# A change to a kernel

A Trainium2 kernel in raw Bass. Each change is traced through the code before it is run; then its result is given, and at the end why.

## The inputs

From the reference program:

~~~python
kernel_name = 'mk_xattn_seq_d2_seqx_r4_0f86f0'
~~~

The reference program's inputs, by name, type and shape:

~~~text
x: float32 [4, 512, 512]
ctx_2048: float32 [4, 64, 512]
mask_BxS2_bf1: bool [4, 64]
mask_BxS2_ik0: int32 [4, 64]
L0_xattn_ln1_w: float32 [512]
L0_xattn_ln1_b: float32 [512]
L0_xattn_q_w: float32 [512, 512]
L0_xattn_q_b: float32 [512]
L0_xattn_k_w: float32 [512, 512]
L0_xattn_k_b: float32 [512]
L0_xattn_v_w: float32 [512, 512]
L0_xattn_v_b: float32 [512]
L0_xattn_cproj_w: float32 [512, 512]
L0_xattn_cproj_b: float32 [512]
L0_xattn_ln2_w: float32 [512]
L0_xattn_ln2_b: float32 [512]
L0_xattn_fc_w: float32 [512, 2048]
L0_xattn_fc_b: float32 [2048]
L0_xattn_proj_w: float32 [2048, 512]
L0_xattn_proj_b: float32 [512]
L1_xattn_q_w: float32 [512, 512]
L1_xattn_q_b: float32 [512]
L1_xattn_kv_w: float32 [512, 1024]
L1_xattn_kv_b: float32 [1024]
L1_xattn_out_w: float32 [512, 512]
L1_xattn_out_b: float32 [512]
L1_xattn_postnorm_w: float32 [512]
L1_xattn_mlp_w1: float32 [512, 2048]
L1_xattn_mlp_b1: float32 [2048]
L1_xattn_mlp_w2: float32 [2048, 512]
L1_xattn_mlp_b2: float32 [512]
~~~

## The kernel

This version passes the check below. Parts that the changes do not touch are left out, as marked.

~~~python
from contextlib import ExitStack
import concourse.bass as bass
from concourse import mybir
F32 = mybir.dt.float32
F32R = mybir.dt.float32r
U8 = mybir.dt.uint8
I32 = mybir.dt.int32
ACT = mybir.ActivationFunctionType
ALU = mybir.AluOpType
AX_X = mybir.AxisListType.X
ds = bass.ds
P = 128
B, S, D = 4, 512, 512
C = 64
H, HD = 16, 32
INNER = 4 * D
KT = D // P
TT = S // P
HG = P // HD
G = H // HG
NK = S + C
ROWMASK, ROWMAX = 3 * HD, 3 * HD + 1
VW = 2 * HD + 2
BIG = 2.0 ** 126
PRING = 5
NGRP = INNER // D
NCH = D // P
FC1_BANK = (0, 1, 2, 0)
HALF = TT // 2
PAIRS = HG // 2
ONE = 1
class Layer:
    def __init__(self, index, mlp_units, att_units):
        self.index = index
        self.units = att_units
        self.before = mlp_units
NU_MLP = 2 * KT * NGRP
LAYERS = [Layer(0, 0, 0), Layer(1, NU_MLP, 6 * KT)]
STEPS = [(j, t) for j in range(HG) for t in range(TT + 1)]
# ... lines 40 to 47 stand in the diff
def max_items(c, i, last):
    if last and c == G - 1:
        return []
    if i < SHIFT:
        return [(c, NSTEP - SHIFT + i)]
    if last and c == G - 2:
        return [(c + 1, 2 * (i - SHIFT) + m) for m in range(2)] if i < TURN else []
    return [(c + 1, i - SHIFT)]
def max_turns(c, last):
    if last and c == G - 1:
        return {}
    if last and c == G - 2:
        return {SHIFT: (c, 1), (SHIFT + TURN) // 2: (c + 1, 0), TURN: (c + 1, 1)}
    return {SHIFT: (c, 1), TURN: (c + 1, 0)}
def turn_name(c, pair):
    return f"R{c}{pair}" if c < G else "nR00"
def fillers(c, last):
    if c < 2:
        names = (f"Q{c + 2}", f"K{c + 2}", f"KC{c + 2}")
# ... lines 67 to 76 stand in the diff
    for c in range(G):
        turn = [(i + 0.5, 1, turn_name(*of)) for i, of in max_turns(c, last).items()]
        out += [u for _, _, u in sorted(fillers(c, last) + turn)]
    out += [f"B{k}" for k in range(KT)] if last else ["nV0", "nV1", "B0", "nV2", "B1", "nV3", "B2", "nV4", "B3"]
    return out + [f"O{t}" for t in range(TT)]
FIRST = ([f"nT{k}" for k in range(KT)] + ["nC", "nQ0", "nK0", "nKC0", "nQ1", "nK1", "nKC1"]
         + [f"nV{t}" for t in range(TT - 1)] + ["nR00"] + [f"nV{t}" for t in range(TT - 1, TT + 1)])
def first_max(t, part):
    at = 2 * t + part
    if t == TT - 1:
        return range(10 + 2 * part, min(12 + 2 * part, NSTEP - SHIFT))
    return range((10 * at + 5) // 6, (10 * at + 15) // 6)
BODIES1 = {False: results(False), True: results(True)}
FIRST0 = ["C", "T0", "K0", "T1", "K1", "T2", "T3", "Q0", "Q1"]
def results0(first, last):
    p = (lambda *ts: []) if first else (lambda *ts: [f"pO{t}" for t in ts])
    n = (lambda *us: []) if last else (lambda *us: [f"n{u}" for u in us])
    out = ["Q2", "V"] + p(0) + ["Q3"]
    out += n("C") + p(1) + n("T0", "K0", "T1", "K1", "T2")
    out += p(2) + n("T3") + p(3) + n("Q0")
    out += n("Q1")
    return out + ([f"O{t}" for t in range(TT)] if last else [])
FRONT, BODY, REAR = "front", "body", "rear"
UNITS0 = {FRONT: results0(True, False), BODY: results0(False, False), REAR: results0(False, True)}
USES0 = len(UNITS0[BODY])
BEGIN0 = {FRONT: len(FIRST0), BODY: len(FIRST0) + len(UNITS0[FRONT]) - USES0}
BEGIN0[REAR] = BEGIN0[BODY]
def use0(u, kind=None):
    return FIRST0.index(u) if kind is None else BEGIN0[kind] + UNITS0[kind].index(u)
def since(b, per, n):
    return b * per + ((max(n, 0) if isinstance(b, int) and b == 0 else n) + ONE)
def split_by_act(names):
    return [u for u in names if u.lstrip("n")[0] not in "RBO"]
USES, SPLITS = len(BODIES1[False]), len(split_by_act(BODIES1[False]))
def use1(u, last=False, first=False):
    return FIRST.index(u) if first else len(FIRST) + BODIES1[last].index(u)
def split1(u, last=False, first=False):
    return split_by_act(FIRST).index(u) if first else \
        len(split_by_act(FIRST)) + split_by_act(BODIES1[last]).index(u)
def hi_by_act(i):
    return True
def lo_by_pool(i):
    j, t = STEPS[i % NSTEP]
    return t in (1, 3) or (t == TT and j % 2 == 0)
def hi_count(i):
    return sum(not hi_by_act(m) for m in range(i + 1))
def lo_count(i):
    return sum(lo_by_pool(m) == lo_by_pool(i) for m in range(i + 1))
HI_POOL = sum(not hi_by_act(m) for m in range(BSTEP))
LO_POOL = sum(lo_by_pool(m) for m in range(BSTEP))
STACK = 16 * 13
def stack_count(c):
    return 16 * 7 if c < 2 else STACK
def at(base, b, per, n):
    return b * per + (base + max(n, 0) + ONE)
def program(nc, x, ctx, mask_bool, mask_int, w, x1, xm, x2, q_parts, k_parts, out):
    es = ExitStack()
    with es:
        def sb(name, shape, dt):
            return es.enter_context(nc.sbuf_tensor(name, shape, dt))
        started = []
        def sem(name):
            started.append(es.enter_context(nc.semaphore(name)))
            return started[-1]
        bank = [es.enter_context(nc.psum_tensor(f"bank{i}", [P, 512], F32)) for i in range(8)]
# ... lines 142 to 152 left out
        NR_ATT = (2 * KT * S + 2 * KT * C + 2 * HG * S + 2 * HG * NK + 5 * H * VW
# ... lines 154 to 166 left out
        nT = rows_[0:H // 2, :].rearrange("p (s a n) -> p s a n", s=2, a=2)
        zeros = rows_[H:H + 1, :].bitcast(F32)
# ... lines 169 to 171 left out
        xT_, cT_, QS_, KS_, VP_, ph_, pl_ = cut(RA, [
            2 * KT * S, 2 * KT * C, 2 * HG * S, 2 * HG * NK, 5 * H * VW, PRING * S, PRING * S])
# ... lines 174 to 177 left out
        VP = VP_.rearrange("p (t h n) -> p t h n", t=5, h=H)
# ... lines 179 to 236 left out
        pb_full = sem("pb_full")
        pb_free = sem("pb_free")
# ... lines 239 to 242 left out
        maxed = [[sem(f"maxed{i}_{a}") for a in range(2)] for i in range(2)]
# ... lines 244 to 338 left out
        def wait_apart(eng, *waits):
            for sem_, v in waits:
                eng.wait_ge(sem_, v)
            eng.sem_inc(passed, 1)
        block = es.enter_context(nc.Block())
        @block.sync
        def _(sp):
# ... lines 346 to 410 left out
            def attention1():
# ... lines 412 to 416 left out
                def stack(nb, c, half, xs=(0, 1)):
                    to = stacked[c % 2][half]
                    heads = slice(2 * half, 2 * half + 2)
                    for x in xs:
# ... lines 421 to 423 left out
                        for r, part in enumerate(order_):
                            sp.dma_start(dst_[r * HD:(r + 1) * HD, c % 2, heads, :].bitcast(F32),
                                         rows_of[:, heads, part, :]).then_inc(to, 16)
# ... lines 427 to 430 left out
                def max_row(c, pair):
                    sp.dma_start(QS[ROWMAX:ROWMAX + 1, c % 2, 2 * pair:2 * pair + 2, :]
                                 .rearrange("o j (q n) -> o (j q) n", n=P).bitcast(F32),
                                 nT[:, c % 2, pair, :].bitcast(F32)).then_inc(maxed[c % 2][pair], 16)
                def residual(b):
                    sp.dma_start(tok, src[:, ds(b, 1), :, :]).then_inc(xres_loaded, 16)
                def batch(b, last):
                    def sums(h):
                        sp.wait_ge(sg_ready, at(0, b, H, h + 1))
# ... lines 440 to 450 left out
                    for c in range(G):
# ... lines 452 to 455 left out
                        def pair(half, xs=(0, 1)):
                            wait_apart(sp, (s_full, at(0, b, BSTEP, NSTEP * c + 2 * (TT + 1) * (half + 1))))
                            stack(nb, nc_, half, xs)
                        turned = max_turns(c, last)
                        def turned_row(i):
                            of, pair = turned[i]
                            wait_apart(sp, (pb_free, at(0, b, USES, use1(turn_name(of, pair), last) + 1)))
                            max_row(of % G, pair)
                        if last and c == G - 1:
                            wait_apart(sp, (pb_full, at(0, b, USES, use1(f"R{G - 1}1", last) + 1)),
# ... lines 466 to 470 left out
                        if c == 2 and not last:
                            wait_apart(sp, (pb_full, at(0, b, USES, use1(f"nT{KT - 1}") + 1)))
                            residual(b)
                        if SHIFT in turned:
                            turned_row(SHIFT)
                        if ahead:
                            wait_apart(sp, (pb_free, at(0, b, USES, use1(f"{pre}Q{nc_}", last) + 1)))
                            parts(0, nb, nc_)
                        sums(HG * c)
                        if (SHIFT + TURN) // 2 in turned:
                            turned_row((SHIFT + TURN) // 2)
                        if ahead:
                            pair(0, (0,))
                        sums(HG * c + 1)
                        if ahead:
                            wait_apart(sp, (pb_free, at(0, b, USES, use1(f"{pre}KC{nc_}", last) + 1)))
                            parts(1, nb, nc_)
                        if TURN in turned:
                            turned_row(TURN)
                        if ahead:
                            pair(0, (1,))
                        sums(HG * c + 2)
                        if ahead:
                            pair(1)
                    sums(H - 1)
# ... lines 496 to 500 left out
                    for t in range(TT):
                        wait_apart(sp, (pb_free, at(0, b, USES, use1(f"O{t}", last) + 1)))
# ... lines 503 to 507 left out
                for c in range(2):
                    sp.wait_ge(pb_free, use1(f"nQ{c}", first=True) + 1 + ONE)
# ... lines 510 to 513 left out
                    sp.wait_ge(pb_free, use1(f"nKC{c}", first=True) + 1 + ONE)
# ... lines 515 to 517 left out
                sp.wait_ge(pb_free, use1("nR00", first=True) + 1 + ONE)
# ... lines 519 to 584 left out
        def _(pool):
# ... lines 586 to 602 left out
            def split(dsts, srcs, u, before):
                pool.wait_ge(raw_loaded[u % 2], 16 * ((before + u) // 2) + 16)
                for (hi, _), s in zip(dsts, srcs):
                    last = pool.tensor_scalar(hi, s, 1.0, 0.0, ALU.mult, ALU.add)
                last.then_inc(w_hi, 1)
                pool.wait_ge(w_hi, before + u + 1 + ONE)
                for (hi, lo), s in zip(dsts, srcs):
                    last = pool.tensor_tensor(lo, s, hi.bitcast(F32), ALU.subtract)
# ... lines 611 to 625 left out
            def attention_weights(L):
# ... lines 627 to 632 left out
                for i in range(2):
                    first = before + KT + i * 2 * KT
                    def put_kv(u):
# ... lines 636 to 638 left out
                        pair = raw[:, u % 2, :].rearrange("p (n two) -> p two n", two=2)
                        split([(W[:, 1 + i, 0, k, c0:c0 + D // 2], W[:, 1 + i, 1, k, c0:c0 + D // 2])],
                              [pair[:, i, :]], u, first)
# ... lines 642 to 646 left out
            def mlp_group_weights(L, g):
# ... lines 648 to 653 left out
                elif g == 0:
                    pool.wait_ge(pb_full, at(0, B - 1, USES, use1("KC3", True) + 1))
                elif g == 1 and L.index == 0:
                    pool.wait_ge(pb0_full, since(B - 1, USES0, use0("O3", REAR) + 1))
                elif g == 1:
                    pool.wait_ge(pb_full, at(0, B - 1, USES, use1("O3", True) + 1))
# ... lines 660 to 721 left out
            def attention1():
                def batch(b, last):
                    more = mlp_group_weights(LAYERS[1], 0) if last else None
                    for n in range(BSTEP):
                        m, r = C if STEPS[n % NSTEP][1] == TT else P, n % PRING
# ... lines 727 to 734 left out
                        if last and n >= 2 * NSTEP and n % 5 == 0:
                            next(more, None)
                        t, at_t = divmod(n - 3 * NSTEP, TT + 1)
# ... lines 738 to 759 left out
        def _(act):
# ... lines 761 to 764 left out
            def turned_mlp(L, nb, u, b3=3):
# ... lines 766 to 768 left out
                for i in range(2):
# ... lines 770 to 772 left out
                    else:
                        op = act.activation(src[:, i, :], src[:, i, :], ACT.Copy, scale=par("post_w", k + i))
                op.then_inc(act_own, 1)
                wait_apart(act, (act_own, at(base(L, 4), nb, 4, u + 1)))
                act.activation(yT[:, nb, 0, k:k + 2, (u // 2) * HALF * P:(u // 2 + 1) * HALF * P], src, ACT.Copy)\
                    .then_inc(y_hi, 1)
            def attention0():
# ... lines 780 to 787 left out
                def turned(nb, b, k, kind=None):
                    src = full(b, f"T{k}" if kind is None else f"nT{k}", kind)
# ... lines 790 to 792 left out
                    act.activation(xT0[:, 0, k, :], src[:, :], ACT.Copy).then_inc(in_hi, 1)
                def context(b, kind=None):
                    src = full(b, "C" if kind is None else "nC", kind)
                    act.activation(cT0[:, 0, :, :], src[:, :].rearrange("p (k n) -> p k n", k=KT),
                                   ACT.Copy).then_inc(in_hi, 1)
                def keys_hi(nb, b, kind=None):
# ... lines 799 to 801 left out
                    act.activation(kk[:, 0, :], kf, ACT.Copy).then_inc(kh_ready, 1)
                def values(b, kind):
# ... lines 804 to 806 left out
                    for i in range(2):
                        for a in range(PAIRS):
                            rows, o = slice(i * C, (i + 1) * C), (2 * a + i) * HD
                            last = act.activation(
                                VB[rows, 0, :, a, o:o + HD],
                                src[rows, :].rearrange("p (c n) -> p c n", c=G)[:, :, o:o + HD], ACT.Copy)
                    last.then_inc(v_hi, 1)
                def q_hi(b, u, kind, of):
                    c = int(u[-1])
                    src = full(b, u, kind)
                    act.wait_ge(s0_full, since(of, 2 * G, 2 * c - 2))
# ... lines 818 to 824 left out
                def p_hi_(b, c):
                    act.wait_ge(o0_full, since(b, G, c - 1))
                    for a in range(PAIRS):
                        act.wait_ge(pt_full, since(b, 2 * G, 2 * c + a + 1))
                        act.activation(PT[:, c % 2, a, 0, :], bank[4 + a][:, :], ACT.Copy).then_inc(pt_hi, 1)
# ... lines 830 to 878 left out
                def weights_hi(i):
                    act.wait_ge(w0_loaded[i], 16 + ONE)
                    for k in range(KT):
                        act.activation(W[:, (1, 2, 0, 3)[i], 0, k, :], first_w[i][:, k, :], ACT.Copy).then_inc(w0_hi, 1)
                context(0)
                sqrt(0)
                weights_hi(0)
                act.wait_ge(consts, 3 + ONE)
                turned(0, 0, 0)
                turned(0, 0, 1)
                weights_hi(2)
                keys_hi(0, 0)
                turned(0, 0, 2)
                turned(0, 0, 3)
                q_hi(0, "Q0", None, 0)
                q_hi(0, "Q1", None, 0)
                weights_hi(1)
                act.wait_ge(zeroed, 4 + ONE)
                exp(0, 0)
                weights_hi(3)
                batch(0, FRONT)
                with act.Fori(1, B - 1) as b:
                    batch(b, BODY)
                batch(B - 1, REAR)
            def attention1():
                def full(b, u, last, first):
                    n = use1(u, last, first)
                    act.wait_ge(pb_full, at(0, b, USES, n + 1))
                    return bank[n % 2]
                def hi(b, u, last=False, first=False):
                    kind = u.lstrip("n")
                    if kind[0] in "QK":
                        c = int(kind[-1])
                        own = b + 1 if u[0] == "n" and not first else b
                        if not (first and c == 0):
                            wait_apart(act, (parted["QK".index(kind[0])][(c + 1) % 2],
                                             at(0, own, 32, 16 * ((c - 1) // 2 + 1) if c else 0)))
                    src = full(b, u, last, first)
                    if kind[0] == "T":
                        dst, src = xT[:, 0, int(kind[1:]), :], src[:, :]
                    elif kind == "C":
                        dst, src = cT[:, 0, :, :], src[:, 0:KT * C].rearrange("p (k n) -> p k n", k=KT)
                    elif kind[0] == "V":
                        t = int(kind[1:])
                        if not first:
                            wait_apart(act, (pv_step, at(0, b, BSTEP, BSTEP - TT + t)))
                        m = C if t == TT else P
                        dst, src = VP[0:m, t, :, 0:HD], src[0:m, :].rearrange("p (h d) -> p h d", h=H)
                    elif kind[0] == "Q":
                        act.activation(qt[:, 0, :], src[:, :], ACT.Identity, bias=par("q_b1", int(kind[1:])))\
                            .then_inc(act_out, 1)
                        return
                    else:
                        o, n = (S, C) if kind[1] == "C" else (0, S)
                        act.activation(kt[:, 0, o:o + n], src[:, 0:n], ACT.Identity, bias=par("k_b1", int(kind[-1])))\
# ... lines 934 to 939 stand in the diff
                        before = n - PRING
                        waits = [(s_full, at(0, b, BSTEP, n + 1))]
                        if before < 0:
                            waits += [(p_lo, at(0, b, BSTEP - LO_POOL, 0)), (p_lo_pool, at(0, b, LO_POOL, 0))]
                        elif lo_by_pool(before):
                            waits += [(p_lo_pool, at(0, b, LO_POOL, lo_count(before)))]
                        else:
                            waits += [(p_lo, at(0, b, BSTEP - LO_POOL, lo_count(before)))]
                        if hi_by_act(n):
                            waits += [(pv_step, at(0, b, BSTEP, n - PRING + 1))]
                        wait_apart(act, *waits)
                        src = bank[4 + n % 2][0:m, :]
                        if hi_by_act(n):
                            act.activation(ph[0:m, r, :], src, ACT.Exp, scale=SCALE1)
                        act.activation(pf[0:m, r, :], src, ACT.Exp, scale=SCALE1).then_inc(p_exp, 1)
                    def o_out(h):
                        wait_apart(act, (pv_step, at(0, b, BSTEP, (h + 1) * (TT + 1))),
                                   (o_moved[h % 2], at(0, b, 128, 16 * (h // 2))), (o_free, at(0, b, H, h - 1)))
                        act.activation(sg[0:2 * HD + 1, h % 2, :], bank[6 + h % 2][0:2 * HD + 1, :], ACT.Copy)\
# ... lines 959 to 966 stand in the diff
                            h, t = divmod(n - LAG - 1, TT + 1)
                            if t == TT and h >= 0:
                                o_out(h)
                            if last and c == G - 1 and i == OPEN_NORM + 3:
                                sqrt_mlp(LAYERS[1], 0)
                            if i == NSTEP - 1 and NSTEP in at_step:
                                hi(b, at_step[NSTEP], last)
                    def as_hi_(k):
                        if k == 0:
                            wait_apart(act, (pv_step, at(0, b, BSTEP, BSTEP)))
                        wait_apart(act, (pb_free, at(0, b, USES, use1(f"B{k}", last) + 1)))
                        act.activation(AS[0][:, :, k, :], oa[:, k, :].rearrange("p (t n) -> p t n", t=TT),
                                       ACT.Identity, bias=par("v_b1", k)).then_inc(as_hi, 1)
                    if not last:
                        hi(b, "nV0")
                        hi(b, "nV1")
                        o_out(H - 1)
                        as_hi_(0)
                        hi(b, "nV2")
                        as_hi_(1)
                        hi(b, "nV3")
                        as_hi_(2)
                        hi(b, "nV4")
                        as_hi_(3)
                    else:
                        o_out(H - 1)
                        for k in range(KT - 1):
                            as_hi_(k)
                        for u in range(2):
                            turned_mlp(LAYERS[1], 0, u, 2 + u % 2)
                        as_hi_(KT - 1)
# ... lines 998 to 1005 stand in the diff
            def mlp(L):
                b1 = col["fc_b" if L.index == 0 else "mlp_b1"]
                def batch(b, g, ahead):
                    def gelu(i):
                        n = base(L, NGRP * NCH) + g * B * NCH + i
                        wait_apart(act, (f_full, b * NCH + (n + 1 + ONE)), (g_lo, b * NCH + (n - min(i, 1) + ONE)))
                        act.activation(gf[:, i % 2, :], bank[FC1_BANK[i]][:, :], ACT.Gelu_apprx_tanh,
                                       bias=cols[:, b1 + g * NCH + i:b1 + g * NCH + i + 1]).then_inc(g_act, 1)
                    gelu(0)
                    gelu(1)
                    if ahead:
                        sqrt_mlp(L, b + 1)
                    gelu(2)
                    if ahead:
                        turned_mlp(L, b + 1, 0)
                        turned_mlp(L, b + 1, 1)
                    gelu(3)
                    if ahead:
                        turned_mlp(L, b + 1, 2)
                        turned_mlp(L, b + 1, 3)
                for b in range(B):
                    batch(b, 0, b < B - 1)
                for g in range(1, NGRP):
                    with act.Fori(0, B) as b:
                        batch(b, g, False)
            act.wait_ge(consts, 2 + ONE)
            attention0()
            mlp(LAYERS[0])
            attention1()
            mlp(LAYERS[1])
        @block.vector
        def _(dve):
            own = [0]
            def link(ins):
                own[0] += 1
                ins.then_inc(dve_own, 1)
                dve.wait_ge(dve_own, own[0] + ONE)
            def norm0(nb):
                norm0_stats(nb)
                norm0_apply(nb)
            def norm0_stats(nb):
                dve.wait_ge(tok_loaded, at(0, nb, 16, 16))
                for t in range(TT):
                    last = dve.bn_stats(stats[:, t, :], tok0[:, t, :])
                last.then_inc(tok_normed, 1)
                wait_apart(dve, (tok_normed, at(0, nb, 3, 1)))
                for t in range(TT):
                    last = dve.bn_aggr(mv[:, t, :], stats[:, t, :])
# ... lines 1054 to 1101 left out
            def split_lo(dst, src, hi, sem_):
                dve.tensor_tensor(dst, src, hi.bitcast(F32), ALU.subtract).then_inc(sem_, 1)
# ... lines 1104 to 1121 left out
            dve.tensor_copy(pick.rearrange("p (h n) -> p h n", h=H),
                            ident[C:C + EARLY, C:C + H].unsqueeze(2).to_broadcast([EARLY, H, HD]))
# ... lines 1124 to 1128 left out
            def attention0():
# ... lines 1130 to 1158 left out
                def q_lo(of, u, kind=None):
                    c = int(u[-1])
                    dve.wait_ge(q_hi_ready, at(0, of, G, c + 1))
# ... lines 1162 to 1196 left out
                def batch(b, kind):
# ... lines 1198 to 1213 left out
                    if ahead:
                        context(b + 1, "nC", kind)
# ... lines 1216 to 1273 left out
                keys(0, 0, 1, "K1")
                keys_lo(0)
                turned(0, 2, "T2")
                turned(0, 3, "T3")
                q_lo(0, "Q0")
                q_lo(0, "Q1")
                weights_lo(1)
                less_max(0, 0)
                inv_sum(0, 0)
                batch(0, FRONT)
                with dve.Fori(1, B - 1) as b:
                    batch(b, BODY)
                batch(B - 1, REAR)
            def attention1():
                def lo(b, u, last=False, first=False):
                    kind = u.lstrip("n")
                    dve.wait_ge(act_out, at(0, b, SPLITS, split1(u, last, first) + 1))
                    src = bank[use1(u, last, first) % 2]
                    if kind[0] == "T":
                        k = int(kind[1:])
                        split_lo(xT[:, 1, k, :], src[:, :], xT[:, 0, k, :], pb_free)
                    elif kind == "C":
                        split_lo(cT[:, 1, :, :], src[:, 0:KT * C].rearrange("p (k n) -> p k n", k=KT),
                                 cT[:, 0, :, :], pb_free)
                    elif kind[0] == "V":
                        t = int(kind[1:])
                        m = C if t == TT else P
                        split_lo(VP[0:m, t, :, HD:2 * HD], src[0:m, :].rearrange("p (h d) -> p h d", h=H),
                                 VP[0:m, t, :, 0:HD], pb_free)
                    elif kind[0] == "Q":
                        dve.scalar_tensor_tensor(out=qt[:, 1, :], in0=src[:, :], scalar=par("q_b1", int(kind[1:])),
                                                 in1=qt[:, 0, :].bitcast(F32), op0=ALU.add,
                                                 op1=ALU.subtract).then_inc(pb_free, 1)
                    else:
                        o, n = (S, C) if kind[1] == "C" else (0, S)
                        dve.scalar_tensor_tensor(out=kt[:, 1, o:o + n], in0=src[:, 0:n], scalar=par("k_b1", int(kind[-1])),
                                                 in1=kt[:, 0, o:o + n].bitcast(F32), op0=ALU.add,
                                                 op1=ALU.subtract).then_inc(pb_free, 1)
                def max_step(nb, c, i):
                    j, t = STEPS[i]
                    dve.wait_ge(mm_full, at(0, nb, BSTEP, NSTEP * c + i + 1))
                    if t < TT:
                        dve.tensor_reduce(nm_main[:, TT * j + t:TT * j + t + 1], bank[2 + i % 2][:, :], AX_X, ALU.max,
                                          negate=True).then_inc(mm_free, 1)
                    else:
                        dve.tensor_reduce(nm_ctx[:, TT * j:TT * j + TT],
                                          bank[2 + i % 2][:, 0:TT * C].rearrange("p (q n) -> p q n", q=TT),
                                          AX_X, ALU.max, negate=True).then_inc(mm_free, 1)
                def max_join(nb, c, pair):
# ... lines 1323 to 1333 stand in the diff
                            return
                        m, r = C if STEPS[n % NSTEP][1] == TT else P, n % PRING
                        if hi_by_act(n):
                            dve.wait_ge(p_exp, at(0, b, BSTEP, n + 1))
                        else:
                            dve.wait_ge(p_hi, at(0, b, HI_POOL, hi_count(n)))
                        split_lo(pl[0:m, r, :], pf[0:m, r, :], ph[0:m, r, :], p_lo)
                    def o_sum(h):
                        j = h % HG
                        dve.wait_ge(sg_ready, at(0, b, H, h + 1))
                        dve.tensor_tensor(oa[HD * j:HD * j + HD, h // HG, :], bank[6 + h % 2][HD:2 * HD, :],
                                          sg[0:HD, h % 2, :], ALU.add).then_inc(o_free, 1)
                    def inverse(q):
                        if q == 0:
                            for r in range(2):
                                dve.wait_ge(o_moved[r], at(0, b, 128, 16 * EARLY // 2))
                        part = s_early[:, q * P:(q + 1) * P]
                        dve.reciprocal(part, part).then_inc(r_ready, 1)
                    def inverse_last():
                        for r in range(2):
                            dve.wait_ge(o_moved[r], at(0, b, 128, 128))
                        dve.reciprocal(s_last, s_last).then_inc(r_ready, 1)
                    def scaled(k):
                        n = use1(f"B{k}", last)
                        if k == KT - 1:
                            dve.wait_ge(o_free, at(0, b, H, H))
                        dve.wait_ge(pb_full, at(0, b, USES, n + 1))
                        dve.tensor_tensor(oa[:, k, :], bank[n % 2][:, :], oa[:, k, :], ALU.mult).then_inc(pb_free, 1)
                    def as_lo_(k):
                        dve.wait_ge(as_hi, at(0, b, KT, k + 1))
                        dve.scalar_tensor_tensor(
                            out=AS[1][:, :, k, :], in0=oa[:, k, :].rearrange("p (t n) -> p t n", t=TT),
                            scalar=par("v_b1", k), in1=AS[0][:, :, k, :].bitcast(F32),
                            op0=ALU.add, op1=ALU.subtract).then_inc(as_lo, 1)
                    for c in range(G):
                        at_step = {s0 + n + 1: u for s0, n, u in fillers(c, last)}
                        turns = max_turns(c, last)
                        for i in range(NSTEP):
                            n = NSTEP * c + i
                            for of, m in max_items(c, i, last):
                                max_step(b + of // G, of % G, m)
                            if i + 1 in turns:
                                of, pair = turns[i + 1]
                                max_join(b + of // G, of % G, pair)
# ... lines 1378 to 1386 stand in the diff
                            if last and c == G - 1:
                                if i == OPEN_NORM:
                                    norm_stats(LAYERS[1], 0)
                                if i == OPEN_NORM + 4:
                                    norm_inverse(LAYERS[1], 0)
                                    norm_apply(LAYERS[1], 0)
                                    norm_apply(LAYERS[1], 1)
                                if 12 <= i < 16:
                                    inverse(i - 12)
                                if i >= 17:
                                    scaled(i - 17)
                        for i in (NSTEP, NSTEP + 1):
                            if i in at_step:
                                lo(b, at_step[i], last)
                    lo_p(BSTEP - 1)
                    o_sum(H - 2)
                    if not last:
                        inverse(0)
                        inverse(1)
                        lo(b, "nV0")
                        inverse(2)
                        inverse(3)
                        lo(b, "nV1")
                        o_sum(H - 1)
                        for k in range(2):
                            scaled(k)
                            as_lo_(k)
                            lo(b, f"nV{k + 2}")
                        inverse_last()
                        scaled(2)
                        as_lo_(2)
                        lo(b, "nV4")
                        scaled(3)
                        as_lo_(3)
                    else:
                        o_sum(H - 1)
                        for k in range(KT - 1):
                            as_lo_(k)
                        inverse_last()
                        turned_mlp(LAYERS[1], 0, 0, 2)
                        scaled(KT - 1)
                        turned_mlp(LAYERS[1], 0, 1, 3)
                        as_lo_(KT - 1)
                        for u in range(2, 4):
                            turned_mlp(LAYERS[1], 0, u, 2 + u % 2)
                    for t in range(TT):
                        n = use1(f"O{t}", last)
                        dve.wait_ge(pb_full, at(0, b, USES, n + 1))
                        dve.wait_ge(xres_biased, at(0, b, TT, t + 1))
                        dve.tensor_tensor(tok[:, t, :], bank[n % 2][:, :], tok[:, t, :], ALU.add).then_inc(pb_free, 1)
                for u in FIRST[:FIRST.index("nV0")]:
                    lo(0, u, first=True)
                    if u == "nKC0":
                        dve.memset(VP[:, :, :, 2 * HD:VW].bitcast(F32), 1.0).then_inc(consts, 1)
                for t in range(TT - 1):
                    for i in first_max(t, 0):
                        max_step(0, 0, i)
                    if t:
                        lo(0, f"nV{t - 1}", first=True)
                    for i in first_max(t, 1):
# ... lines 1447 to 1453 stand in the diff
                lo(0, f"nV{TT - 1}", first=True)
                lo(0, f"nV{TT}", first=True)
                with dve.Fori(0, B - 1) as b:
                    batch(b, False)
                batch(B - 1, True)
            def mlp(L):
                def batch(b, g, ahead):
                    n0_ = base(L, NGRP * NCH) + g * B * NCH
                    def gelu(i):
                        dve.wait_ge(g_act, b * NCH + (n0_ + i + 1 + ONE))
                        if i == 0:
                            dve.wait_ge(a_full, b * NCH + (n0_ + ONE))
                        dve.tensor_copy(gs[:, 0, i, :], gf[:, i % 2, :]).then_inc(g_hi, 1)
                        dve.wait_ge(g_hi, b * NCH + (n0_ + i + 1 + ONE))
                        split_lo(gs[:, 1, i, :], gf[:, i % 2, :], gs[:, 0, i, :], g_lo)
                    def onto_bias(ts):
                        dve.wait_ge(acc_loaded[b], 16 * (L.index + 1) + ONE)
                        dve.wait_ge(brow_loaded, 16 * (2 * L.index + 2) + ONE)
                        for t in ts:
                            a = acc_[:, ds(b * (TT * D) + t * D, D)]
                            dve.tensor_tensor(a, a, brow[:, :], ALU.add).then_inc(biased, 1)
                    gelu(0)
                    if ahead:
                        norm_stats(L, b + 1)
                    gelu(1)
                    if ahead:
                        norm_inverse(L, b + 1)
                        norm_apply(L, 2 * b + 2)
                    if g == 0 and b:
                        onto_bias(range(HALF))
                    gelu(2)
                    if ahead:
                        turned_mlp(L, b + 1, 0)
                        norm_apply(L, 2 * b + 3)
                        turned_mlp(L, b + 1, 1)
                    gelu(3)
                    if ahead:
                        turned_mlp(L, b + 1, 2)
                        turned_mlp(L, b + 1, 3)
                    if g == 0:
                        onto_bias(range(HALF if b else 0, TT))
                    for t in range(TT):
                        dve.wait_ge(a_full, b * NCH + (n0_ + t + 1 + ONE))
                        if g == 0:
                            dve.wait_ge(biased, at(base(L, TT), b, TT, t + 1))
                        a = acc_[:, ds(b * (TT * D) + t * D, D)]
                        dve.tensor_tensor(a, bank[4 + t][:, :], a, ALU.add).then_inc(acc_added, 1)
                for b in range(B):
                    batch(b, 0, b < B - 1)
# ... lines 1503 to 1510 left out
        def _(pe):
# ... lines 1512 to 1524 left out
            def attention0():
# ... lines 1526 to 1619 left out
                def batch(b, kind):
# ... lines 1621 to 1633 left out
                    if ahead:
                        context(b + 1, b, "nC", kind)
# ... lines 1636 to 1691 left out
            def attention1():
                U = LAYERS[1].before
                def free(b, u, last, first):
                    n = use1(u, last, first)
                    pe.wait_ge(pb_free, at(0, b, USES, n - 1))
                    return bank[n % 2]
                def project(b, u, part, parts, last=False, first=False):
                    kind = u.lstrip("n")
                    nb = b if first else b + 1
                    n = use1(u, last, first)
                    dst = free(b, u, last, first) if part == 0 else bank[n % 2]
# ... lines 1703 to 1712 left out
                    else:
                        if first:
                            pe.wait_ge(pb_free, use1("nC", first=True) + 1 + ONE)
                            pe.wait_ge(w_lo, U + {"Q": KT, "K": 3 * KT, "V": 5 * KT}[kind[0]] + ONE)
                        elif kind == "Q0":
                            wait_apart(pe, (pb_free, at(0, b, USES, use1("nC", last) + 1)))
                        mine = [(k, a, d) for k in range(KT) for a, d in HL]
                        mine = mine[len(mine) * part // parts:len(mine) * (part + 1) // parts]
# ... lines 1721 to 1732 left out
                    if part == parts - 1:
                        op.then_inc(pb_full, 1)
                def max_step(nb, c, i):
# ... lines 1736 to 1738 left out
                    pe.wait_ge(mm_free, at(0, nb, BSTEP, NSTEP * c + i - 1))
# ... lines 1740 to 1747 left out
                def max_turn(b, u, nb, c, pair, last=False, first=False):
                    dst = free(b, u, last, first)
                    wait_apart(pe, (nm_ready, at(0, nb, 2 * G, 2 * c + pair + 1)))
                    pe.transpose(dst[0:H // 2, 0:P], nm[:, H // 2 * pair:H // 2 * (pair + 1)], ident[:, :])\
                        .then_inc(pb_full, 1)
                def batch(b, last):
                    def scores(n):
                        c, i = divmod(n, NSTEP)
                        j, t = STEPS[i]
                        if t == 0 and j % 2 == 0:
                            wait_apart(pe, (maxed[c % 2][j // 2], at(0, b, 32, 16 * (c // 2 + 1))))
# ... lines 1759 to 1762 left out
                    def values(n):
                        j, t = STEPS[n % NSTEP]
                        h = HG * (n // NSTEP) + j
                        m = C if t == TT else P
                        if t == 0:
                            wait_apart(pe, (o_free, at(0, b, H, h - 1)))
# ... lines 1769 to 1776 left out
                    def output(t, ks):
# ... lines 1778 to 1785 left out
                        if KT - 1 in ks:
                            op.then_inc(pb_full, 1)
                    def spread_inverse(k):
# ... lines 1789 to 1797 left out
                        op.then_inc(pb_full, 1)
                    for c in range(G):
                        at_step = {s0 + part: (u, part, n) for s0, n, u in fillers(c, last) for part in range(n)}
                        turns = max_turns(c, last)
                        for i in range(NSTEP):
                            scores(NSTEP * c + i)
                            for of, m in max_items(c, i, last):
                                max_step(b + of // G, of % G, m)
                            if NSTEP * c + i >= LAG:
                                values(NSTEP * c + i - LAG)
                            if i in at_step:
                                u, part, n = at_step[i]
                                project(b, u, part, n, last)
                            if last and c == G - 1 and i >= 17:
                                spread_inverse(i - 17)
                            if i in turns:
                                of, pair = turns[i]
                                max_turn(b, turn_name(of, pair), b + of // G, of % G, pair, last)
# ... lines 1816 to 1844 left out
                for u in FIRST[:FIRST.index("nV0")]:
                    project(0, u, 0, 1, first=True)
                pe.wait_ge(consts, 5 + ONE)
                for t in range(TT):
                    if t == TT - 1:
                        max_turn(0, "nR00", 0, 0, 0, first=True)
                    for part in range(2):
                        for i in first_max(t, part):
                            max_step(0, 0, i)
                        project(0, f"nV{t}", part, 2, first=True)
# ... lines 1855 to 1859 left out
            def mlp(L):
# ... lines 1861 to 1910 left out
                else:
                    pe.wait_ge(pb_free, at(0, B - 1, USES, use1("O3", True) + 1))
# ... lines 1913 to 1952 left out
~~~

## The check

Each version is built for the chip and then run in the instruction-level simulator with its race detector on. The run must end, and the outputs must be finite and agree with the reference within bounds. A version can fail by a data race, a semaphore race, a deadlock, NaN or inf, wrong values, a read of memory that it has not written, or a refusal by the build. The simulator fills memory that was never written with NaN and refuses most reads of bytes that still belong to an earlier tile.

## Change 1, to the kernel above

~~~diff
--- before.py
+++ after.py
@@ -40,8 +40,8 @@
 NSTEP = len(STEPS)
 BSTEP = G * NSTEP
 SCALE0, SCALE1 = HD ** -0.5, 1.0 / HD
-TURN = 17
-SHIFT = 7
+TURN = 15
+SHIFT = 5
 OPEN_NORM = 4
 EARLY = H - HG
 LAG = 4
@@ -67,10 +67,10 @@
     else:
         names = () if last else (f"nQ{c - 2}", f"nK{c - 2}", f"nKC{c - 2}")
     turns = c == 1 and not last
-    spans = ((0, 3), (3, 3), (8, 1)) if turns else ((0, 6), (8, 6), (14, 2))
+    spans = ((0, 4), (6, 3), (9, 1)) if turns else ((0, 4), (6, 6), (12, 2))
     plan = [(s0, n, u) for (s0, n), u in zip(spans, names)]
     if turns:
-        plan += [(s0, 1, f"nT{k}") for k, s0 in enumerate((9, 11, 13, 15))] + [(18, 1, "nC")]
+        plan += [(s0, 1, f"nT{k}") for k, s0 in enumerate((10, 12, 13, 16))] + [(17, 1, "nC")]
     return plan
 def results(last):
     out = []
@@ -934,6 +934,11 @@
                             .then_inc(act_out, 1)
                         return
                     act.activation(dst, src, ACT.Copy).then_inc(act_out, 1)
+                def max_turned(b, u, nb, c, pair, last=False, first=False):
+                    n = use1(u, last, first)
+                    wait_apart(act, (pb_full, at(0, b, USES, n + 1)), (pb_free, at(0, b, USES, n)),
+                               (maxed[c % 2][pair], at(0, nb, 32, 16 * (c // 2))))
+                    act.activation(nT[:, c % 2, pair, :], bank[n % 2][0:H // 2, 0:P], ACT.Copy).then_inc(pb_free, 1)
                 def batch(b, last):
                     def exp(n):
                         m, r = C if STEPS[n % NSTEP][1] == TT else P, n % PRING
@@ -959,8 +964,12 @@
                             .then_inc(sg_ready, 1)
                     for c in range(G):
                         at_step = {s0 + n: u for s0, n, u in fillers(c, last)}
+                        turns = max_turns(c, last)
                         for i in range(NSTEP):
                             n = NSTEP * c + i
+                            if i - 1 in turns:
+                                of, pair = turns[i - 1]
+                                max_turned(b, turn_name(of, pair), b + of // G, of % G, pair, last)
                             exp(n)
                             if i in at_step:
                                 hi(b, at_step[i], last)
@@ -998,8 +1007,11 @@
                         for u in range(2, 4):
                             turned_mlp(LAYERS[1], 0, u, 2 + u % 2)
                 act.activation(cols[:, NPAR + 3:NPAR + 4], cols[:, NPAR:NPAR + 1], ACT.Exp)
-                for u in split_by_act(FIRST):
-                    hi(0, u, first=True)
+                for u in FIRST:
+                    if u == "nR00":
+                        max_turned(0, u, 0, 0, 0, first=True)
+                    else:
+                        hi(0, u, first=True)
                 with act.Fori(0, B - 1) as b:
                     batch(b, False)
                 batch(B - 1, True)
@@ -1323,11 +1335,6 @@
                     dve.wait_ge(mm_free, at(0, nb, BSTEP, NSTEP * c + NSTEP // 2 * (pair + 1)))
                     mine = slice(H // 2 * pair, H // 2 * (pair + 1))
                     dve.tensor_tensor(nm[:, mine], nm_main[:, mine], nm_ctx[:, mine], ALU.min).then_inc(nm_ready, 1)
-                def max_turned(b, u, nb, c, pair, last=False, first=False):
-                    n = use1(u, last, first)
-                    dve.wait_ge(pb_full, at(0, b, USES, n + 1))
-                    dve.wait_ge(maxed[c % 2][pair], at(0, nb, 32, 16 * (c // 2)))
-                    dve.tensor_copy(nT[:, c % 2, pair, :], bank[n % 2][0:H // 2, 0:P]).then_inc(pb_free, 1)
                 def batch(b, last):
                     def lo_p(n):
                         if n < 0 or lo_by_pool(n):
@@ -1378,9 +1385,6 @@
                             lo_p(n - 1)
                             if i in at_step:
                                 lo(b, at_step[i], last)
-                            if i in turns:
-                                of, pair = turns[i]
-                                max_turned(b, turn_name(of, pair), b + of // G, of % G, pair, last)
                             h, t = divmod(n - LAG - 2, TT + 1)
                             if t == TT and h >= 0:
                                 o_sum(h)
@@ -1447,7 +1451,6 @@
                         max_step(0, 0, i)
                 max_join(0, 0, 0)
                 lo(0, f"nV{TT - 2}", first=True)
-                max_turned(0, "nR00", 0, 0, 0, first=True)
                 for part in range(2):
                     for i in first_max(TT - 1, part):
                         max_step(0, 0, i)
~~~

### Trace

1. Hunks in order.
 - Constants: `TURN` 17→15, `SHIFT` 7→5. These feed `max_items`, `max_turns`, `first_max`, and every PE, DVE and SP loop that uses them.
 - `fillers`: new spans and new `nT`/`nC` places, which alter the order of uses of banks 0 and 1.
 - ACT gains `max_turned`: reads `bank[n % 2]`, writes `nT`, waits on `pb_full`, `pb_free`, `maxed`, increments `pb_free`.
 - ACT `batch` calls it at `i - 1 in turns`, before `exp(n)`.
 - ACT prologue walks all of `FIRST` rather than `split_by_act(FIRST)`.
 - DVE loses the definition of `max_turned`, the call in the loop, and the prologue call for `nR00`.

2. Derived numbers. `HG = 4`, `TT = 4`, `G = 4`, so `NSTEP = 20` and `BSTEP = 80`. An ordinary group c does `(c, NSTEP - SHIFT + i)` for i = 0..4, which is items 15..19 of c. For i = 5..19 it does `(c + 1, i - SHIFT)`, which is items 0..14 of c+1. The next group starts at item 15, so the hand-over between groups is complete.

3. Do the joins still follow their items? The last item of pair 1 of c is 19 at i = 4, and `max_join` runs at `i + 1 in turns`, so 5 = `SHIFT`. Pair 0 of c+1 ends with item 9 at i = 14, and its join is at 15 = `TURN`. In the last batch at c = G-2, i = 5..14 gives `2 * (i - SHIFT) + m`, items 0..19. Pair 0 ends at i = 9, and (5+15)//2 = 10 is its turn. These agree.

4. Filler order. For c = 0 the uses sort as Q2 at 0, R01 at 5.5, K2 at 6, KC2 at 12, R10 at 15.5. PE projects Q2 at i = 0..3, turns at 5, K2 at 6..11, KC2 at 12..13, turns at 15. In c = 1 (not last) the order is nQ0 0..3, R11 at 5, nK0 6..8, nKC0 9, nT0..nT2 at 10, 12, 13, R20 at 15, nT3 at 16, nC at 17. The issue order matches `results`.

5. The new ACT access. ACT may read PSUM and write SBUF, and a Copy into `nT` has the same shapes as the removed `tensor_copy`. For `nR00`, ACT waits `pb_full` for n+1 and `pb_free` for n, so all previous drains, those on DVE included, are counted before its own increment. DVE's next drain, `lo(0, "nV3")`, waits on `act_out` from a later ACT instruction, and the PSUM page states that the ScalarE queue is strict FIFO. No cycle shows here: `nV2` is drained by DVE after `max_join(0, 0, 0)`, which needs only items 0..9.

6. The start of batch 0 has no previous group to supply its first items. Who computes items 0..14 of group 0? `first_max` does, in both PE and DVE. By hand for t = 0..2, with at = 0..5: ranges 0–1, 2–3, 4, 5–6, 7–8, 9. That is items 0..9.

7. For t = 3 the code returns `range(10 + 2 * part, min(12 + 2 * part, NSTEP - SHIFT))`. Part 0 is range(10, min(12, 15)) = 10, 11. Part 1 is range(12, min(14, 15)) = 12, 13. With `SHIFT` = 7 the limit was 13, giving 10, 11, 12, and the batch went on at item 13. Now the prologue stops at 13 and the batch begins at 15. Is item 14 done elsewhere? On DVE the printed kernel shows the whole prologue tail: the `first_max(TT - 1, part)` loops, then `lo` of `nV3` and `nV4`, then the `Fori`. Nothing adds 14. On PE the loop over `first_max(t, part)` is printed; lines 1855 to 1859 are left out, but DVE alone settles how many `mm_free` increments occur.

8. Effect on the counts. `at` adds `ONE`, so thresholds are event counts plus 1, and semaphores start at 1 by that convention (the start itself is in left-out lines). After the prologue DVE has done 14 reductions: `mm_free` = 15. PE, by its printed calls, has done 14: `mm_full` = 15.
 - PE at i = 0: `max_step(0, 0, 15)` waits `mm_free` ≥ `at(0, 0, 80, 14)` = 15. It passes and raises `mm_full` to 16.
 - DVE at i = 0: `max_step(0, 0, 15)` waits `mm_full` ≥ `at(0, 0, 80, 16)` = 17. It blocks at 16.
 - PE at i = 1: `max_step(0, 0, 16)` waits `mm_free` ≥ `at(0, 0, 80, 15)` = 16. It stands at 15, and only the blocked DVE can raise it.

9. Can either side be released another way? The visible increments of `mm_free` are the two reductions inside DVE's `max_step`. `mm_full` belongs to PE's max products, and PE issues none past item 15. Were the unseen PE lines to issue one more, DVE would stop at a later item: its own release count stays one short, and the pair 1 `max_join` wait for 20 reductions, `at(0, 0, 80, 20)` = 21, would see at most 20. So the mismatch ends in a block either way.

10. Does something else fail first? `scores(0)` needs `maxed[0][0]`, whose chain is `nR00` on ACT, then the SP wait on `pb_free`, then `max_row`; step 5 found it ordered. `nm` pair 0 was joined and transposed with 0..9 complete. The unwritten `nm_ctx` columns for j = 2 would be read only by the pair 1 join, which is never reached. The `nT` reuse wait on `maxed` for c = 0 is 16*0 + 1, met at once. Later laps on ACT are not reached.

11. Weighing. The move to ACT looks consistent in its order. The certain fault is the prologue: two items per part cap t = 3 at four items, while `NSTEP - SHIFT` = 15 needs five. Item 14 is skipped, and PE and DVE should wait for each other on `mm_free` and `mm_full` at the second step of batch 0 in the second attention, on every schedule. The forecast is a hang.

Verdict before the run: it deadlocks (chance of passing: 3 in 100).

### Result

The version deadlocked.

~~~text
DeadlockException: Deadlock detected!
simulate(): machine quiescent with 14 timeline(s) still parked — deadlock:
  Core 0: DVE waits for PE, PE waits for DVE.
  The program has branches, so an instruction said to be still to come may never run.
  Core 0: DVE is stuck at I-6070 (TensorReduce, kernel.py:1328): mm_full (Sem127) is 16 and must be >= 17. PE I-10108 (Matmult, kernel.py:1744) adds 1 on each pass of its loop, and PE is stuck in that loop at I-10122; 144 more instructions would add to it.
  Core 0: PE is stuck at I-10122 (Matmult, kernel.py:1744): mm_free (Sem128) is 15 and must be >= 16. DVE I-6070 (TensorReduce, kernel.py:1328) would add 1, but DVE is stuck at it; 144 more instructions would add to it.
  Core 0: PL is stuck at I-1593 (EventSemaphore, just before kernel.py:729): p_exp (Sem131) is 3 and must be >= 5. ACT I-2889 (Activation, kernel.py:959) adds 1 on each pass of its loop, and ACT is stuck in that loop at I-2904; 159 more instructions would add to it.
  Cor
~~~

## Trying a fix

Steps 7 and 8 found this fault. `mm_full` at 16 with 17 awaited by DVE, and `mm_free` at 15 with 16 awaited by PE, are its counts. `SHIFT = 5` set it off; the last branch of `first_max`, shared by PE and DVE, must also supply item 14.

~~~diff
--- before.py
+++ after.py
@@ -85,5 +85,5 @@
     at = 2 * t + part
     if t == TT - 1:
-        return range(10 + 2 * part, min(12 + 2 * part, NSTEP - SHIFT))
+        return range(10 + 3 * part, min(13 + 3 * part, NSTEP - SHIFT))
     return range((10 * at + 5) // 6, (10 * at + 15) // 6)
 BODIES1 = {False: results(False), True: results(True)}
~~~

The parts become items 10, 11, 12 and 13, 14, so both engines finish 15 items and batch 0 starts at item 15 with `mm_full` and `mm_free` at 16. PE waits for the reduction two items back, and DVE runs these reductions before `lo` of `nV3`, so no cycle arises. No buffer grows. The remaining risk is a fault in the moved drains or the unprinted waits, which the early hang hid; the printed orders agree. Chance of passing: 85 in 100.

The patched version passed the check.

The pass confirms that the prologue now reaches item 14 and that, in the simulator, the drains moved to ACT bring no race and no wrong value; the patched version was not run on a chip. The patch cures the fault: PE and DVE both take their items from `first_max`, and no wait is changed. It gives up no part of the change, and the printed code shows no other place to mend.

## Why change 1 failed

The waits on `mm_full` and `mm_free` in `max_step` are computed from the item number, while these semaphores count executed steps, so every earlier item must have been issued. The rule comes from the code. Before the change, `SHIFT` = 7 put the end of the prologue before item 13, so t = 3 needed three items, within the four that two per part allow. The Trainium skill's page on debugging hangs lists unsatisfiable semaphore waits as a cause, so a chip would hang too; not run.

The trace in hindsight. Steps 7 and 8 decided it: the semaphore values they predicted are those that the run showed, and they fit one skipped item.

Step 4 is false where it says "In c = 1 (not last) the order is nQ0 0..3": `c < 2` gives Q3, K3 and KC3 there; nQ0, nK0 and nKC0 come at c = 2.

Step 11 is false in "at the second step of batch 0" for DVE, which blocks at i = 0; PE alone is at i = 1.

Steps 7 and 9 touched left-out PE lines; the value of `mm_full` in the message fits no extra PE step. The start value of 1 in step 8 also rested on left-out lines and is borne out by the message. The patched version leaves the move to ACT as it stood, and its pass agrees with step 5.

To carry over. When a constant that sets where a steady loop takes over is changed, list the prologue's items by hand and check that they end exactly where the loop starts, since a cap such as `min` can hide a fixed per-part count that falls short.
